# A change to a kernel

A Trainium2 kernel in raw Bass. Each change is traced through the code before it is run; then its result is given, and at the end why.

## The reference

~~~python
import numpy as np
import jax
import jax.numpy as jnp
def _softmax(x, axis=-1):
    return jax.nn.softmax(x, axis=axis)
def _gelu(x):
    return jax.nn.gelu(x, approximate=True)
def _silu(x):
    return jax.nn.silu(x)
def _sigmoid(x):
    return jax.nn.sigmoid(x)
def _layernorm(x, axis=-1, eps=1e-05):
    m = jnp.mean(x, axis=axis, keepdims=True)
    v = jnp.var(x, axis=axis, keepdims=True)
    return (x - m) / jnp.sqrt(v + eps)
def _scatter_add(tgt, idx, src, axis=0):
    return tgt.at[idx].add(src)
def _segment_sum(src, seg, n):
    return jax.ops.segment_sum(src, seg, n)
kernel_name = 'mk_rec_standalone_d1_rec_r8_078547'
def setup_inputs(seed: int=0):
    np.random.seed(seed)
    _w = jnp.asarray
    def _rec_inputs():
        import jax
        import jax.numpy as jnp
        _rk = jax.random.key(seed)
        r_inputs = -4.11716e-05 + 1 * jax.random.normal(jax.random.fold_in(_rk, 1), (2048, 64, 256), jnp.float32)
        return r_inputs
    r_inputs = _rec_inputs()
    def _L0_rec_setup():
        import jax, jax.numpy as jnp
        import numpy as np
        B, N, D = (1024, 64, 256)
        key = jax.random.key(seed)
        inputs = jax.random.normal(key, (B, N, D), dtype=jnp.float32)
        return {'inputs': inputs}
    _L0_rec_all = _L0_rec_setup()
    _L0_rec_in = {k: v for k, v in _L0_rec_all.items() if k in ()}
    del _L0_rec_all
    return {'r_inputs': r_inputs}
def reference(r_inputs):
    import jax
    import jax.numpy as jnp
    def _L0_rec_ref(inputs):
        import jax, jax.numpy as jnp
        import numpy as np
        B, N, D = (1024, 64, 256)
        Z = jnp.einsum('bnd,bmd->bnm', inputs, inputs)
        n = inputs.shape[1]
        li, lj = jnp.tril_indices(n, k=-1)
        return Z[:, li, lj]
    y = _L0_rec_ref(r_inputs)
    return y
_drawn_inputs = setup_inputs
def setup_inputs(seed=0):
    import zlib
    import numpy as np
    out = dict(_drawn_inputs(seed))
    spreads = {}
    factors = {}
    for name, (base, spread) in spreads.items():
        noise = np.random.default_rng([zlib.crc32(name.encode()), seed]).standard_normal(out[name].shape)
        drawn = base * np.exp(spread * noise) if base else spread * noise
        out[name] = jnp.asarray(drawn.astype(out[name].dtype))
    for name, factor in factors.items():
        out[name] = (out[name] * factor).astype(out[name].dtype)
    return out
~~~

## The kernel

This version passes the check below.

~~~python
from contextlib import ExitStack
import concourse.bass as bass
from concourse import mybir
F32 = mybir.dt.float32
NOT_EQUAL = mybir.AluOpType.not_equal
PARTS = 128
HALF = PARTS // 2
BLOCK = 32
QUADRANTS = PARTS // BLOCK
SIDES = 2
def first_column(i):
    return i * (i - 1) // 2
def gram_lower_triangle(nc: bass.Bass, x: bass.AP, y: bass.AP):
    BATCHES, ROWS, DIM = x.shape
    PACKED = y.shape[1]
    JOINED = ROWS // BLOCK
    CHUNKS = DIM // BLOCK
    SLOTS = 2
    TILE = QUADRANTS * SIDES * SLOTS
    PER_SIDE = QUADRANTS * SLOTS
    GROUP = SIDES * PARTS
    TILES = GROUP // TILE
    GROUPS = BATCHES // GROUP
    IN_RING = 8
    TURNED_RING = 2
    SETS = 2
    BANKS = 4
    BANK_ROWS = 4
    PART_ROWS = BANKS * BANK_ROWS
    PARTS_OF_TRIANGLE = ROWS // PART_ROWS
    ARRAY_TILES = QUADRANTS * SIDES
    AHEAD = TURNED_RING
    GIVEN_BY_TILES = TILES // SETS
    GIVEN_A_GROUP = GIVEN_BY_TILES + 2 * (PARTS_OF_TRIANGLE // SETS)
    x_pairs = x.rearrange("b (i r) d -> (b i) (r d)", r=JOINED)
    with ExitStack() as stack:
        def sbuf(name, shape):
            return stack.enter_context(nc.sbuf_tensor(name, shape, F32))
        def semaphore(name):
            return stack.enter_context(nc.semaphore(name))
        x_in = sbuf("x_in", [PARTS, IN_RING, SIDES * SLOTS, JOINED * DIM])
        x_turned = sbuf("x_turned", [PARTS, TURNED_RING, SIDES * SLOTS, CHUNKS, ROWS])
        products = sbuf("products", [PARTS, ROWS, PARTS])
        packed_rows = sbuf("packed_rows", [PARTS, SIDES, PACKED])
        identity = sbuf("identity", [PARTS, PARTS])
        bank_sets = [stack.enter_context(nc.psum_tensor(f"bank_set{s}", [PARTS, BANKS, 2 * BANK_ROWS, ROWS], F32))
                     for s in range(SETS)]
        loaded = [semaphore(f"loaded{k}") for k in range(IN_RING)]
        turned = semaphore("turned")
        multiplied = semaphore("multiplied")
        given_back = [semaphore(f"set_given_back{s}") for s in range(SETS)]
        unpaired = semaphore("unpaired")
        stored = semaphore("stored")
        zeroed = semaphore("zeroed")
        identity_ready = semaphore("identity_ready")
        block = stack.enter_context(nc.Block())
        def rows_of(part, packer):
            first = part * PART_ROWS + packer * (PART_ROWS // 2)
            return range(max(1, first), first + PART_ROWS // 2)
        def pack(engine, copy, packer, group, part):
            engine.wait_ge(unpaired, group * PARTS_OF_TRIANGLE + (part + 1))
            for i in rows_of(part, packer):
                at = i % PART_ROWS
                row = bank_sets[part % SETS][:, at // BANK_ROWS].rearrange("p (r s) j -> p r s j", s=SIDES)
                last = copy(packed_rows[:, :, first_column(i):first_column(i) + i],
                            row[:, at % BANK_ROWS, :, 0:i])
            last.then_inc(given_back[part % SETS], 1)
        @block.sync
        def _(sync):
            with sync.Fori(0, BATCHES // (TILE * IN_RING)) as lap:
                for k in range(IN_RING):
                    sync.wait_ge(turned, lap * IN_RING + (k + 1))
                    first = (lap * IN_RING + k) * (TILE * BLOCK)
                    sync.dma_start(x_in[:, k], x_pairs[bass.ds(first, TILE * BLOCK)].rearrange(
                        "(k p) e -> p k e", p=PARTS)).then_inc(loaded[k], 16)
        @block.gpsimd
        def _(pool):
            pool.sem_inc(turned, IN_RING)
            pool.sem_inc(multiplied, TURNED_RING * ARRAY_TILES)
            pool.sem_inc(given_back[0], 1)
            pool.sem_inc(given_back[1], 1)
            pool.sem_inc(stored, 1)
            nc.gpsimd.memset(identity[:], 0.0).then_inc(zeroed, 1)
            pool.wait_ge(zeroed, 1)
            nc.gpsimd.affine_select(
                out=identity[:], in_=identity[:], compare_op=NOT_EQUAL, fill=1.0, base=0, pattern=[[-1, PARTS]],
                channel_multiplier=1).then_inc(identity_ready, 1)
        @block.vector
        def _(dve):
            def turn(group, t):
                k = t % IN_RING
                laps = TILES // IN_RING
                dve.wait_ge(loaded[k], (group * laps + t // IN_RING + 1) * 16)
                dve.wait_ge(multiplied, (group * TILES + (t + 1)) * ARRAY_TILES)
                nc.vector.transpose(
                    x_turned[:, t % TURNED_RING].rearrange("p k c (i r) -> p k r c i", r=JOINED),
                    x_in[:, k].rearrange("p k (r c d) -> p k r c d", r=JOINED, c=CHUNKS)).then_inc(turned, 1)
            def pack_group(group):
                dve.wait_ge(stored, group * (SIDES * 16) + 1)
                for part in range(PARTS_OF_TRIANGLE):
                    pack(dve, nc.vector.tensor_copy, 1, group, part)
            for t in range(AHEAD):
                turn(0, t)
            with dve.Fori(0, GROUPS - 1) as group:
                for t in range(AHEAD, TILES + AHEAD):
                    turn(group, t)
                pack_group(group)
            for t in range(AHEAD, TILES):
                turn(GROUPS - 1, t)
            pack_group(GROUPS - 1)
        @block.tensor
        def _(pe):
            def multiply(group, q, s):
                pe.wait_ge(given_back[s], group * GIVEN_A_GROUP + q + 1)
                pe.wait_ge(turned, group * TILES + q * SETS + (IN_RING + s + 1))
                for slot in range(SLOTS):
                    for c in range(CHUNKS):
                        for g in range(QUADRANTS):
                            for side in range(SIDES):
                                rows = x_turned[g * BLOCK:(g + 1) * BLOCK, s, side * SLOTS + slot, c, :]
                                done = nc.tensor.matmul(
                                    bank_sets[s][side * HALF:(side + 1) * HALF, g, slot, :], rows, rows,
                                    start=c == 0, stop=c == CHUNKS - 1)
                                if slot == SLOTS - 1 and c == CHUNKS - 1:
                                    done.then_inc(multiplied, 1)
            def unpair(group, part):
                s = part % SETS
                if part == 0:
                    for other in range(SETS):
                        pe.wait_ge(given_back[other], group * GIVEN_A_GROUP + (GIVEN_BY_TILES + 1))
                elif part >= SETS:
                    pe.wait_ge(given_back[s], group * GIVEN_A_GROUP + (GIVEN_BY_TILES + 2 * (part // SETS) + 1))
                for i in range(max(1, part * PART_ROWS), (part + 1) * PART_ROWS):
                    at = i % PART_ROWS
                    last = nc.tensor.transpose(
                        bank_sets[s][:, at // BANK_ROWS].rearrange("p (r s) j -> p r (s j)", s=SIDES)[:, at % BANK_ROWS],
                        products[:, i, :], identity[:])
                last.then_inc(unpaired, 1)
            pe.wait_ge(identity_ready, 1)
            with pe.Fori(0, GROUPS) as group:
                with pe.Fori(0, TILES // SETS) as q:
                    for s in range(SETS):
                        multiply(group, q, s)
                for part in range(PARTS_OF_TRIANGLE):
                    unpair(group, part)
        @block.scalar
        def _(act):
            def keep(group, q, s):
                act.wait_ge(multiplied, (group * TILES + q * SETS + (TURNED_RING + s + 1)) * ARRAY_TILES)
                nc.scalar.copy(
                    products[:, :, bass.ds((q * SETS + s) * PER_SIDE, PER_SIDE)].rearrange(
                        "p i (b g) -> p i b g", g=QUADRANTS),
                    bank_sets[s][:, :, 0:SLOTS, :].rearrange("p g b i -> p i b g")).then_inc(given_back[s], 1)
            def store(group):
                for s in range(SETS):
                    act.wait_ge(given_back[s], group * GIVEN_A_GROUP + (GIVEN_A_GROUP + 1))
                rows = y[bass.ds(group * GROUP, GROUP)].rearrange("(t s u) c -> s t u c", s=SIDES, u=PER_SIDE)
                for side in range(SIDES):
                    act.dma_start(rows[side], packed_rows[:, side, :]).then_inc(stored, 16)
            with act.Fori(0, GROUPS) as group:
                with act.Fori(0, TILES // SETS) as q:
                    for s in range(SETS):
                        keep(group, q, s)
                act.wait_ge(stored, group * (SIDES * 16) + 1)
                for part in range(PARTS_OF_TRIANGLE):
                    pack(act, nc.scalar.copy, 0, group, part)
                store(group)
            act.wait_ge(stored, GROUPS * (SIDES * 16) + 1)
def kernel(r_inputs):
    import numpy as np
    from concourse import bacc
    from concourse.bass_utils import run_bass_kernel_spmd
    x = np.ascontiguousarray(r_inputs)
    batches, rows, _ = x.shape
    nc = bacc.Bacc("TRN2", target_bir_lowering=False, num_devices=1)
    x_dram = nc.dram_tensor("x_dram", x.shape, F32, kind="ExternalInput").ap()
    y_dram = nc.dram_tensor("y_dram", (batches, rows * (rows - 1) // 2), F32, kind="ExternalOutput").ap()
    gram_lower_triangle(nc, x_dram, y_dram)
    result = run_bass_kernel_spmd(nc, [{"x_dram": x}], core_ids=[0])
    return result.results[0]["y_dram"]
~~~

## The check

Each version is built for the chip and then run in the instruction-level simulator with its race detector on. The run must end, and the outputs must be finite and agree with the reference within bounds. A version can fail by a data race, a semaphore race, a deadlock, NaN or inf, wrong values, a read of memory that it has not written, or a refusal by the build. The simulator fills memory that was never written with NaN and refuses most reads of bytes that still belong to an earlier tile.

## Change 1, to the kernel above

~~~diff
--- before.py
+++ after.py
@@ -13,159 +13,198 @@
 def gram_lower_triangle(nc: bass.Bass, x: bass.AP, y: bass.AP):
     BATCHES, ROWS, DIM = x.shape
     PACKED = y.shape[1]
-    JOINED = ROWS // BLOCK
+    JOINED = 8
     CHUNKS = DIM // BLOCK
     SLOTS = 2
-    TILE = QUADRANTS * SIDES * SLOTS
-    PER_SIDE = QUADRANTS * SLOTS
+    PER_QUADRANT = SIDES * SLOTS
+    TILE = QUADRANTS * PER_QUADRANT
+    TILES = BATCHES // TILE
+    PER_SIDE = TILE // SIDES
     GROUP = SIDES * PARTS
-    TILES = GROUP // TILE
     GROUPS = BATCHES // GROUP
+    GROUP_TILES = GROUP // TILE
     IN_RING = 8
-    TURNED_RING = 2
     SETS = 2
     BANKS = 4
-    BANK_ROWS = 4
-    PART_ROWS = BANKS * BANK_ROWS
-    PARTS_OF_TRIANGLE = ROWS // PART_ROWS
+    BANK_SLOTS = 8
     ARRAY_TILES = QUADRANTS * SIDES
-    AHEAD = TURNED_RING
-    GIVEN_BY_TILES = TILES // SETS
-    GIVEN_A_GROUP = GIVEN_BY_TILES + 2 * (PARTS_OF_TRIANGLE // SETS)
-    x_pairs = x.rearrange("b (i r) d -> (b i) (r d)", r=JOINED)
+    PAIRS = TILES // SETS
+    GROUP_PAIRS = GROUP_TILES // SETS
+    PAIR_ROWS = ROWS // GROUP_PAIRS
+    BANK_ROWS = PAIR_ROWS // BANKS
+    LAST_PARTS = 4
+    LAST_ROWS = ROWS // LAST_PARTS
+    LAST_BANK_ROWS = LAST_ROWS // BANKS
+    STEP = 2
+    x_rows = x.rearrange("b (i r) d -> (b i) (r d)", r=JOINED)
     with ExitStack() as stack:
         def sbuf(name, shape):
             return stack.enter_context(nc.sbuf_tensor(name, shape, F32))
         def semaphore(name):
             return stack.enter_context(nc.semaphore(name))
-        x_in = sbuf("x_in", [PARTS, IN_RING, SIDES * SLOTS, JOINED * DIM])
-        x_turned = sbuf("x_turned", [PARTS, TURNED_RING, SIDES * SLOTS, CHUNKS, ROWS])
-        products = sbuf("products", [PARTS, ROWS, PARTS])
-        packed_rows = sbuf("packed_rows", [PARTS, SIDES, PACKED])
+        x_in = sbuf("x_in", [PARTS, IN_RING, JOINED * DIM])
+        x_turned = sbuf("x_turned", [PARTS, SETS, CHUNKS, PER_QUADRANT * ROWS])
+        products = sbuf("products", [PARTS, 2 * ROWS, PARTS])
+        packed_rows = sbuf("packed_rows", [PARTS, 2, SIDES, PACKED])
+        staged_rows = sbuf("staged_rows", [PARTS, PAIR_ROWS, PARTS])
         identity = sbuf("identity", [PARTS, PARTS])
-        bank_sets = [stack.enter_context(nc.psum_tensor(f"bank_set{s}", [PARTS, BANKS, 2 * BANK_ROWS, ROWS], F32))
+        bank_sets = [stack.enter_context(nc.psum_tensor(f"bank_set{s}", [PARTS, BANKS, BANK_SLOTS, ROWS], F32))
                      for s in range(SETS)]
         loaded = [semaphore(f"loaded{k}") for k in range(IN_RING)]
-        turned = semaphore("turned")
-        multiplied = semaphore("multiplied")
+        turned = [semaphore(f"turned{s}") for s in range(SETS)]
         given_back = [semaphore(f"set_given_back{s}") for s in range(SETS)]
+        multiplied = [semaphore(f"multiplied{s}") for s in range(SETS)]
         unpaired = semaphore("unpaired")
-        stored = semaphore("stored")
+        last_unpaired = semaphore("last_unpaired")
+        last_packed = [semaphore("last_packed_by_scalar"), semaphore("last_packed_by_vector")]
+        stored = [semaphore(f"stored{b}") for b in range(2)]
         zeroed = semaphore("zeroed")
         identity_ready = semaphore("identity_ready")
         block = stack.enter_context(nc.Block())
-        def rows_of(part, packer):
-            first = part * PART_ROWS + packer * (PART_ROWS // 2)
-            return range(max(1, first), first + PART_ROWS // 2)
-        def pack(engine, copy, packer, group, part):
-            engine.wait_ge(unpaired, group * PARTS_OF_TRIANGLE + (part + 1))
-            for i in rows_of(part, packer):
-                at = i % PART_ROWS
-                row = bank_sets[part % SETS][:, at // BANK_ROWS].rearrange("p (r s) j -> p r s j", s=SIDES)
-                last = copy(packed_rows[:, :, first_column(i):first_column(i) + i],
-                            row[:, at % BANK_ROWS, :, 0:i])
-            last.then_inc(given_back[part % SETS], 1)
+        def pack_row(copy, group, i, bank, slot, s):
+            return copy(packed_rows[:, group % 2, :, first_column(i):first_column(i) + i],
+                        bank_sets[s][:, bank, slot:slot + SIDES, 0:i])
+        def pack_last(engine, copy, packer):
+            group = GROUPS - 1
+            banks = range(packer * (BANKS // 2), (packer + 1) * (BANKS // 2))
+            engine.wait_ge(stored[group % 2], group // 2 * 16)
+            for part in range(LAST_PARTS):
+                engine.wait_ge(last_unpaired, part + 1)
+                for bank in banks:
+                    for r in range(LAST_BANK_ROWS):
+                        i = part * LAST_ROWS + bank * LAST_BANK_ROWS + r
+                        if i > 0:
+                            last = pack_row(copy, group, i, bank, r * SIDES, part % SETS)
+                last.then_inc(last_packed[packer], 1)
         @block.sync
         def _(sync):
-            with sync.Fori(0, BATCHES // (TILE * IN_RING)) as lap:
-                for k in range(IN_RING):
-                    sync.wait_ge(turned, lap * IN_RING + (k + 1))
-                    first = (lap * IN_RING + k) * (TILE * BLOCK)
-                    sync.dma_start(x_in[:, k], x_pairs[bass.ds(first, TILE * BLOCK)].rearrange(
-                        "(k p) e -> p k e", p=PARTS)).then_inc(loaded[k], 16)
+            for t in range(TILES):
+                k = t % IN_RING
+                if t >= IN_RING:
+                    sync.wait_ge(turned[t % SETS], ((t - IN_RING) // SETS + 2) * STEP)
+                sync.dma_start(x_in[:, k], x_rows[t * PARTS:(t + 1) * PARTS]).then_inc(loaded[k], 16)
+            group = GROUPS - 1
+            rows = y[group * GROUP:(group + 1) * GROUP].rearrange("(q s) c -> q s c", s=SIDES)
+            for part in range(LAST_PARTS):
+                for packer in range(2):
+                    sync.wait_ge(last_packed[packer], part + 1)
+                columns = slice(first_column(max(1, part * LAST_ROWS)), first_column((part + 1) * LAST_ROWS))
+                sync.dma_start(rows[:, :, columns], packed_rows[:, group % 2, :, columns]).then_inc(stored[group % 2], 16)
+            for b in range(2):
+                sync.wait_ge(stored[b], ((GROUPS - 1 - b) // 2 + (1 if b != group % 2 else LAST_PARTS)) * 16)
         @block.gpsimd
         def _(pool):
-            pool.sem_inc(turned, IN_RING)
-            pool.sem_inc(multiplied, TURNED_RING * ARRAY_TILES)
-            pool.sem_inc(given_back[0], 1)
-            pool.sem_inc(given_back[1], 1)
-            pool.sem_inc(stored, 1)
+            for s in range(SETS):
+                pool.sem_inc(turned[s], STEP)
+                pool.sem_inc(given_back[s], 2 * STEP)
             nc.gpsimd.memset(identity[:], 0.0).then_inc(zeroed, 1)
             pool.wait_ge(zeroed, 1)
             nc.gpsimd.affine_select(
                 out=identity[:], in_=identity[:], compare_op=NOT_EQUAL, fill=1.0, base=0, pattern=[[-1, PARTS]],
                 channel_multiplier=1).then_inc(identity_ready, 1)
+            for pair in range(GROUP_PAIRS, PAIRS):
+                group = pair // GROUP_PAIRS - 1
+                first_row = group % 2 * ROWS + pair % GROUP_PAIRS * PAIR_ROWS
+                if pair % GROUP_PAIRS == 0:
+                    for s in range(SETS):
+                        pool.wait_ge(given_back[s], (pair + 2) * STEP - s * (STEP // 2))
+                if pair > GROUP_PAIRS:
+                    pool.wait_ge(unpaired, pair - GROUP_PAIRS)
+                nc.gpsimd.tensor_copy(staged_rows[:], products[:, first_row:first_row + PAIR_ROWS, :]).then_inc(
+                    given_back[1], STEP // 2)
         @block.vector
         def _(dve):
-            def turn(group, t):
-                k = t % IN_RING
-                laps = TILES // IN_RING
-                dve.wait_ge(loaded[k], (group * laps + t // IN_RING + 1) * 16)
-                dve.wait_ge(multiplied, (group * TILES + (t + 1)) * ARRAY_TILES)
+            for t in range(TILES):
+                k, s, pair = t % IN_RING, t % SETS, t // SETS
+                dve.wait_ge(loaded[k], (t // IN_RING + 1) * 16)
+                if pair > 0:
+                    dve.wait_ge(multiplied[s], pair * ARRAY_TILES)
                 nc.vector.transpose(
-                    x_turned[:, t % TURNED_RING].rearrange("p k c (i r) -> p k r c i", r=JOINED),
-                    x_in[:, k].rearrange("p k (r c d) -> p k r c d", r=JOINED, c=CHUNKS)).then_inc(turned, 1)
-            def pack_group(group):
-                dve.wait_ge(stored, group * (SIDES * 16) + 1)
-                for part in range(PARTS_OF_TRIANGLE):
-                    pack(dve, nc.vector.tensor_copy, 1, group, part)
-            for t in range(AHEAD):
-                turn(0, t)
-            with dve.Fori(0, GROUPS - 1) as group:
-                for t in range(AHEAD, TILES + AHEAD):
-                    turn(group, t)
-                pack_group(group)
-            for t in range(AHEAD, TILES):
-                turn(GROUPS - 1, t)
-            pack_group(GROUPS - 1)
+                    x_turned[:, s].rearrange("p c (b r) -> p r c b", r=JOINED),
+                    x_in[:, k].rearrange("p (r c d) -> p r c d", r=JOINED, c=CHUNKS)).then_inc(turned[s], STEP)
+            pack_last(dve, nc.vector.tensor_copy, 1)
         @block.tensor
         def _(pe):
-            def multiply(group, q, s):
-                pe.wait_ge(given_back[s], group * GIVEN_A_GROUP + q + 1)
-                pe.wait_ge(turned, group * TILES + q * SETS + (IN_RING + s + 1))
+            def multiply(step, s):
+                pe.wait_ge(given_back[s], step)
+                pe.wait_ge(turned[s], step)
                 for slot in range(SLOTS):
                     for c in range(CHUNKS):
                         for g in range(QUADRANTS):
                             for side in range(SIDES):
-                                rows = x_turned[g * BLOCK:(g + 1) * BLOCK, s, side * SLOTS + slot, c, :]
+                                at = (slot * SIDES + side) * ROWS
+                                rows = x_turned[g * BLOCK:(g + 1) * BLOCK, s, c, at:at + ROWS]
                                 done = nc.tensor.matmul(
                                     bank_sets[s][side * HALF:(side + 1) * HALF, g, slot, :], rows, rows,
                                     start=c == 0, stop=c == CHUNKS - 1)
                                 if slot == SLOTS - 1 and c == CHUNKS - 1:
-                                    done.then_inc(multiplied, 1)
-            def unpair(group, part):
+                                    done.then_inc(multiplied[s], 1)
+            def unpair(out, row):
+                return nc.tensor.transpose(out.rearrange("p s j -> p (s j)"), row, identity[:])
+            first = 2 * STEP
+            last_of_first_group = first + GROUP_PAIRS * STEP
+            with pe.Fori(first, last_of_first_group, STEP) as step:
+                for s in range(SETS):
+                    multiply(step, s)
+            pe.wait_ge(identity_ready, 1)
+            with pe.Fori(last_of_first_group, first + PAIRS * STEP, STEP) as step:
+                for s in range(SETS):
+                    multiply(step, s)
+                for w in range(PAIR_ROWS):
+                    slot = SLOTS + w % BANK_ROWS * SIDES
+                    last = unpair(bank_sets[1][:, w // BANK_ROWS, slot:slot + SIDES], staged_rows[:, w])
+                last.then_inc(unpaired, 1)
+            group = GROUPS - 1
+            for part in range(LAST_PARTS):
                 s = part % SETS
                 if part == 0:
                     for other in range(SETS):
-                        pe.wait_ge(given_back[other], group * GIVEN_A_GROUP + (GIVEN_BY_TILES + 1))
+                        pe.wait_ge(given_back[other], first + PAIRS * STEP - other * (STEP // 2))
                 elif part >= SETS:
-                    pe.wait_ge(given_back[s], group * GIVEN_A_GROUP + (GIVEN_BY_TILES + 2 * (part // SETS) + 1))
-                for i in range(max(1, part * PART_ROWS), (part + 1) * PART_ROWS):
-                    at = i % PART_ROWS
-                    last = nc.tensor.transpose(
-                        bank_sets[s][:, at // BANK_ROWS].rearrange("p (r s) j -> p r (s j)", s=SIDES)[:, at % BANK_ROWS],
-                        products[:, i, :], identity[:])
-                last.then_inc(unpaired, 1)
-            pe.wait_ge(identity_ready, 1)
-            with pe.Fori(0, GROUPS) as group:
-                with pe.Fori(0, TILES // SETS) as q:
-                    for s in range(SETS):
-                        multiply(group, q, s)
-                for part in range(PARTS_OF_TRIANGLE):
-                    unpair(group, part)
+                    for packed in last_packed:
+                        pe.wait_ge(packed, part - SETS + 1)
+                for w in range(LAST_ROWS):
+                    if part * LAST_ROWS + w > 0:
+                        slot = w % LAST_BANK_ROWS * SIDES
+                        last = unpair(bank_sets[s][:, w // LAST_BANK_ROWS, slot:slot + SIDES],
+                                      products[:, group % 2 * ROWS + part * LAST_ROWS + w])
+                last.then_inc(last_unpaired, 1)
         @block.scalar
         def _(act):
-            def keep(group, q, s):
-                act.wait_ge(multiplied, (group * TILES + q * SETS + (TURNED_RING + s + 1)) * ARRAY_TILES)
-                nc.scalar.copy(
-                    products[:, :, bass.ds((q * SETS + s) * PER_SIDE, PER_SIDE)].rearrange(
-                        "p i (b g) -> p i b g", g=QUADRANTS),
-                    bank_sets[s][:, :, 0:SLOTS, :].rearrange("p g b i -> p i b g")).then_inc(given_back[s], 1)
+            def keep(pair, s):
+                group, in_group = pair // GROUP_PAIRS, pair % GROUP_PAIRS * SETS + s
+                act.wait_ge(multiplied[s], (pair + 1) * ARRAY_TILES)
+                return nc.scalar.copy(
+                    products[:, group % 2 * ROWS:(group % 2 + 1) * ROWS,
+                             in_group * PER_SIDE:(in_group + 1) * PER_SIDE].rearrange(
+                        "p i (g b) -> p i g b", b=SLOTS),
+                    bank_sets[s][:, :, 0:SLOTS, :].rearrange("p g b i -> p i g b"))
             def store(group):
-                for s in range(SETS):
-                    act.wait_ge(given_back[s], group * GIVEN_A_GROUP + (GIVEN_A_GROUP + 1))
-                rows = y[bass.ds(group * GROUP, GROUP)].rearrange("(t s u) c -> s t u c", s=SIDES, u=PER_SIDE)
-                for side in range(SIDES):
-                    act.dma_start(rows[side], packed_rows[:, side, :]).then_inc(stored, 16)
-            with act.Fori(0, GROUPS) as group:
-                with act.Fori(0, TILES // SETS) as q:
-                    for s in range(SETS):
-                        keep(group, q, s)
-                act.wait_ge(stored, group * (SIDES * 16) + 1)
-                for part in range(PARTS_OF_TRIANGLE):
-                    pack(act, nc.scalar.copy, 0, group, part)
-                store(group)
-            act.wait_ge(stored, GROUPS * (SIDES * 16) + 1)
+                rows = y[group * GROUP:(group + 1) * GROUP].rearrange("(q s) c -> q (s c)", s=SIDES)
+                act.dma_start(rows, packed_rows[:, group % 2].rearrange("p s c -> p (s c)")).then_inc(
+                    stored[group % 2], 16)
+            for pair in range(PAIRS):
+                keep(pair, 0).then_inc(given_back[0], STEP)
+                group = pair // GROUP_PAIRS - 1
+                first_row = pair % GROUP_PAIRS * PAIR_ROWS
+                if group < 0:
+                    keep(pair, 1).then_inc(given_back[1], STEP if pair < GROUP_PAIRS - 1 else STEP // 2)
+                    continue
+                if first_row == 0 and group > 0:
+                    act.wait_ge(given_back[0], (pair + 3) * STEP)
+                    store(group - 1)
+                if first_row == 0 and group >= 2:
+                    act.wait_ge(stored[group % 2], group // 2 * 16)
+                act.wait_ge(unpaired, pair - GROUP_PAIRS + 1)
+                keep(pair, 1)
+                for w in range(PAIR_ROWS):
+                    if first_row + w > 0:
+                        last = pack_row(nc.scalar.copy, group, first_row + w, w // BANK_ROWS,
+                                        SLOTS + w % BANK_ROWS * SIDES, 1)
+                last.then_inc(given_back[1], STEP // 2)
+            act.wait_ge(given_back[1], (PAIRS + 2) * STEP - STEP // 2)
+            store(GROUPS - 2)
+            pack_last(act, nc.scalar.copy, 0)
 def kernel(r_inputs):
     import numpy as np
     from concourse import bacc
~~~

### Trace

1. Hunks in order.
 - Constants: `JOINED` 2 to 8, `GROUP_TILES`, `PAIRS`, `STEP = 2`. Values: TILE 16, TILES 128, GROUPS 8, PAIRS 64, GROUP_PAIRS 8, PAIR_ROWS 8, BANK_ROWS 2, LAST_ROWS 16, LAST_BANK_ROWS 4.
 - Buffers: `products` and `packed_rows` get two halves, `staged_rows` is new, `x_in` and `x_turned` are reshaped.
 - Semaphores: `turned`, `multiplied`, `stored` become pairs; `last_unpaired` and `last_packed` are new.
 - Sync: unrolled loads, plus the last group's stores.
 - Pool: new initial counts, copies into `staged_rows`.
 - Vector: one transpose per tile, then `pack_last`.
 - Tensor: multiplies interleaved with transposes into set 1, then a tail.
 - Scalar: keep, pack and store, unrolled.

2. Space. Bytes per partition: x_in 65536, x_turned 16384, products 65536, packed_rows 2·2·2016·4 = 32256, staged_rows 4096, identity 512. The sum is 184320, or 180 KiB, under the roughly 208 KiB usable. PSUM: two sets of 4·8·64·4 = 8 KiB fill the 16 KiB exactly, one 2 KiB bank per index of `BANKS`.

3. Does the new joining put rows in the right place? Partition p of a tile is batch·8 + i. The transpose maps block (r, c) to `"p c (b r) -> p r c b"`, so within a quadrant the column is (batch·8 + i)·8 + r = batch·64 + row. Quadrant g holds batches 4g..4g+3. `at = (slot * SIDES + side) * ROWS` picks batch 4g + 2·slot + side. Each 32-row K block matches chunk c. Right operand.

4. Does the output map agree? `keep` writes column in_group·8 + 2g + slot. After the transpose that column is the partition, and the free index is side·64 + j. The batch in the group is in_group·16 + 4g + 2·slot + side = 2·col + side. `"(q s) c -> q (s c)"` says the same, and so does the sync form. The product is symmetric, so index order inside it does not matter.

5. Input ring. For t = 8, sync waits `turned[0]` ≥ 4: initial 2 plus tile 0's 2. For t = 10, 6: tile 2. For t = 127, `turned[1]` ≥ (59+2)·2 = 122, which is tile 119. Can another increment meet the first wait? Tile 2's transpose needs `multiplied[0]` ≥ 8, and PE needs `turned[0]` ≥ 4 before that, so the only contributors are pool's 2 and tile 0. Each `loaded[k]` has one DMA in flight.

6. PE waits. Pair p has step 4 + 2p. `turned[s]` reaches that with p + 1 transposes. `given_back[0]` reaches it with p calls of `keep(·, 0)`. `multiplied[s]` gains 8 per pair; the DVE wait `pair * ARRAY_TILES` therefore covers the previous reads of x_turned[s]. The Trainium skill's TensorE page states that matmuls start and end in program order, so the final eight increments cover the earlier matmuls.

7. `given_back[1]` has two writers; does a wait see the wrong mix? Act pairs 0..6 add 14 and pair 7 adds 1, so the value is 19. Pool's pair 8 waits for 19 and adds 1, giving 20, what multiply(8,1) needs. For pair 9 the target 22 needs both act 8 and pool 9. Pool 10 needs `unpaired` ≥ 2, after multiply(9,1), so it cannot stand in for act 8. At pair 16 pool waits for 35, and its own pair-16 increment has not been issued; only act 15 completes 35. Final value: 4+14+1+56+56 = 131, which matches act's last wait and PE's `first + PAIRS * STEP - 1`.

8. Suspicion: set 1 holds both products (slots 0, 1) and transposes (slots 2..5) in the same banks, so ScalarE may read while PE writes. For pair ≥ 8 act runs `act.wait_ge(unpaired, pair - GROUP_PAIRS + 1)` before `keep(pair, 1)`, after the last transpose. The next PE write to set 1 waits for act's pack increment. Set 0 is read during transposes, but its banks are different. Do the transposes' start flags destroy sums? multiply(·, 1) has finished all its groups, and each next group begins with `start`; no group is open.

9. `staged_rows`. Pool p waits for `unpaired` ≥ p − 8, the transposes of p − 1, before overwriting. PE reads only after `given_back[1]`, which includes pool p. Pool reads SBUF on both sides, legal for GpSimd.

10. `products` halves. At pair 16, keep writes half 0 for group 2 while pool reads half 1. Was pool 15's read of half 0 finished? multiply(15,1) waited for 34, including pool 15; multiply(16,0) comes later on PE and its `multiplied[0]` releases keep(16,0). Ordered. At pair 16 pool's waits for 36 and 35 cover keep(15,0) and act 15, which follows keep(15,1) on the strict ScalarE FIFO.

11. Row addresses. Pair 8 + n stages rows 8n..8n+7; row w goes to bank w // 2, slot 2 + 2·(w % 2); `pack_row` receives the same bank and slot. Row 0 is skipped and column 0 belongs to row 1. Pair 63 packs rows 56..63 of group 6.

12. Stores. At pair 16 the wait `given_back[0]` ≥ 38 is met by keep(16,0), later on ScalarE than all packs of group 0, then store(0) is issued. Reuse at pair 24 waits `stored[0]` ≥ 16; group 3 `stored[1]` ≥ 16; group 6 `stored[0]` ≥ 48. Each names stores already issued, with no later one yet on that semaphore. After the loop the 131 wait precedes store(6).

13. Tail. PE waits 132 and 131, reads half 1 for group 7, parts alternate sets 0, 1, 0, 1. Parts 2 and 3 wait for both `last_packed` at 1 and 2. Slots are w % 4 · 2, banks w // 4, as in `pack_last`. ScalarE takes banks 0, 1 and VectorE banks 2, 3: no shared bank. Both wait `stored[1]` ≥ 48, i.e. stores 1, 3, 5, the last issued at pair 56. Sync's part stores require both packers, so they cannot meet that 48 early. Final waits: `stored[0]` 64 = four stores; `stored[1]` (3+4)·16 = 112 = seven DMAs.

14. Does a cycle exist? Act p needs unpair p, which needs act p−1 and pool p; pool p needs unpair p−1 and, at group starts, act p−1. Every edge goes backwards in p or, within one p, from act to unpair to pool. Loop trip counts are 8 and 56 with step 2, totalling 64 pairs. The meaning of the third `Fori` argument is not printed; it reads as the step.

15. Weighing: no fault is met. The riskiest access is the shared use of set 1's banks, closed by act's `unpaired` wait before `keep(pair, 1)` and by the split count on `given_back[1]`. The forecast is that the version passes.

Verdict before the run: it passes the check (chance of passing: 85 in 100).

### Result

The version passed the check. It also gave the right result on a Trainium2 chip.

## Why change 1 passed

A near version failed with a data race:

~~~text
RaceCondition: Single-core race (core 0)
WRITE(packed_rows) without proper synchronization with prior op READ(packed_rows) that updates stored1 to 48, but this WRITE only waited on stored1 >= 32. The prior op is SDMA packets on HWDGE queue of Activation (qActDynamicHW) engines 0,1,2,3,4,5,6,7,8,9,10,11,12,13,14,15 (#5 on engine 0).
Prior Instruction I-2153 : ACT DMACopy wait:S[set_given_back0]>=118 out=[dt.float32@y_dram_set+2580480:[[4032, 128], [1, 4032]]] in=[dt.float32@packed_rows_set+4032:[[8064, 128], [1, 4032]]] queue=qActDynamicHW mode=Copy oob_is_err=True cce_op=AluOpType.bypass single_packet=False ant_dge_precooked=True  update:S[stored1]+=16
[cut]
~~~

From that version to this one:

~~~diff
--- before.py
+++ after.py
@@ -68,4 +68,5 @@
             group = GROUPS - 1
             banks = range(packer * (BANKS // 2), (packer + 1) * (BANKS // 2))
+            engine.wait_ge(stored[group % 2], group // 2 * 16)
             for part in range(LAST_PARTS):
                 engine.wait_ge(last_unpaired, part + 1)
@@ -204,5 +205,4 @@
             act.wait_ge(given_back[1], (PAIRS + 2) * STEP - STEP // 2)
             store(GROUPS - 2)
-            act.wait_ge(stored[(GROUPS - 1) % 2], (GROUPS - 1) // 2 * 16)
             pack_last(act, nc.scalar.copy, 0)
 def kernel(r_inputs):
~~~

The weakest place is reuse of `packed_rows` half 1 by the last group. `store(5)` reads that half and is issued at pair 56 (`(pair + 3) * STEP` = 118, the wait in I-2153). VectorE first writes `packed_rows` in `pack_last`, together with ScalarE. In `pack_last` each engine runs `engine.wait_ge(stored[group % 2], group // 2 * 16)`: group 7 gives `stored1` >= 48, all of stores 1, 3 and 5.

In the near version only ScalarE had that wait, after `store(GROUPS - 2)`. VectorE reached its copies through `last_unpaired`, and the tensor engine's part 0 depends on `given_back` 132 and 131, which ScalarE meets before that wait. The strongest `stored1` value that path carries is 32, from ScalarE at pair 48, which fits "only waited on stored1 >= 32". The cut message does not name the writer, but the code leaves only VectorE: after `store(5)`, half 1 is written only in `pack_last`, and ScalarE's writes there come after its own wait for 48.

The rule, from the code and the message: `stored1` >= 48 must be ordered before each engine's write. The DMA page of the Trainium skill says the same: only the full completion count means the transfer is done.

The trace in hindsight. The forecast was right. Step 13 decided it: "Both wait `stored[1]` ≥ 48, i.e. stores 1, 3, 5, the last issued at pair 56" names the very wait that the near version lacked on VectorE. Step 12 supplies the count of issued stores. Step 15 ranks set 1's banks as riskier, though the near failure was in `packed_rows`; both are closed by printed lines. Step 14 rests on a guess about the third `Fori` argument; the result, with right values, settles that reading.

To carry over. When a change gives a second engine writes into a buffer that an earlier DMA reads, check that each writing engine is itself ordered after that DMA's full count; a wait placed late on one engine orders the other only if the other waits on something that comes after it.
